# A change to a kernel

A Trainium2 kernel in raw Bass. Each change is traced through the code before it is run; then its result is given, and at the end why.

## The inputs

From the reference program:

~~~python
kernel_name = 'mk_adaln_ffn_d1_seqx_r4_c95fc1'
~~~

The reference program's inputs, by name, type and shape:

~~~text
x: float32 [32, 64, 1024]
itok_B_8_3872: int32 [32]
L0_cond_log_dt: float32 [64]
L0_cond_C: float32 [64, 64, 2]
L0_cond_log_A_real: float32 [64, 64]
L0_cond_A_imag: float32 [64, 64]
L0_cond_D: float32 [64]
L0_ffn_gate_qweight: int32 [128, 2752]
L0_ffn_gate_scales: float16 [8, 2752]
L0_ffn_gate_zeros: int32 [8, 344]
L0_ffn_up_qweight: int32 [128, 2752]
L0_ffn_up_scales: float16 [8, 2752]
L0_ffn_up_zeros: int32 [8, 344]
L0_ffn_down_qweight: int32 [344, 1024]
L0_ffn_down_scales: float16 [22, 1024]
L0_ffn_down_zeros: int32 [22, 128]
~~~

## The kernel

This version passes the check below. Parts that the changes do not touch are left out, as marked.

~~~python
from contextlib import ExitStack
import numpy as np
import concourse.bass as bass
from concourse import mybir
F32 = mybir.dt.float32
F32R = mybir.dt.float32r
F16 = mybir.dt.float16
BF16 = mybir.dt.bfloat16
I32 = mybir.dt.int32
U16 = mybir.dt.uint16
ALU = mybir.AluOpType
ACT = mybir.ActivationFunctionType
P = 128
B, H, L = 32, 64, 1024
NS = 64
HID, INTER, PACK, GROUP = 1024, 2752, 8, 128
KT = L // P
HG = 4
NG = H // HG
# ... lines 20 to 23 left out
HALF = TOK // 2
HALF_G = NG // 2
KPAD = L + P
TRING = 8
G = 8
NT = 22
TAIL = NT - 1
M_TAIL = INTER - TAIL * P
TILES = 2 * NT
NH = HID // P
ROWS = G * NT
LAG = 11
QRING = 4
TURN_AT, TURN_STEP = 181, 8
# ... lines 38 to 65 left out
def chunk_begun_at(g):
    return next((c for c, (h0, n) in enumerate(CHUNKS) if c >= 2 and h0 // HG - 4 == g), None)
class Count:
    def __init__(self, sem):
        self.sem, self.n = sem, 0
    def inc(self, ins):
        ins.then_inc(self.sem, 1)
# ... lines 73 to 75 left out
def is_tail(tau):
    return tau % NT == TAIL
def full_before(tau):
    return tau - tau // NT
def turns_before(n):
    return sum(TURN_AT + TURN_STEP * j < n for j in range(4))
# ... lines 82 to 91 stand in the diff
def load_order():
    order = [("g", 0), ("u", 0), ("d", 0), ("g", 1), ("u", 1)]
    for tau in range(1, TILES):
        order += [("g", tau + 1)] * (tau + 1 < TILES)
        order += [("u", up_after(tau))] * (up_after(tau) is not None)
# ... lines 97 to 102 stand in the diff
                  ctab, stab, ident_in, out):
    kpad = nc.dram_tensor("kernel_padded", (H, KPAD), F32, kind="Internal").ap()
    rows_back = nc.dram_tensor("rows_backwards", (2, HID // PACK, INTER), I32, kind="Internal").ap()
    zscr = nc.dram_tensor("zeros_plus_one", (3, ROWS, P), BF16, kind="Internal").ap()
    with ExitStack() as ctx:
        def sb(name, shape, dt=F32):
            return ctx.enter_context(nc.sbuf_tensor(name, shape, dt))
        def sem(name):
            return ctx.enter_context(nc.semaphore(name))
        pair = [ctx.enter_context(nc.psum_tensor(f"pair{i}", [P, 2, 512], F32)) for i in range(4)]
        bank = [pair[i // 2][:, i % 2, :] for i in range(8)]
        xs = sb("xs", [P, 2, KT, HALF], F32R)
        ratio = sb("ratio", [P, 2, ROWS])
# ... lines 116 to 121 stand in the diff
                return over.enter_context(nc.sbuf_tensor(name, shape, dt))
            u_all = sbo("u_all", [P, NG, KT, P])
            toep = sbo("toep", [P, TRING, L])
            (e_r, e_l, th_r, th_l, turns, s_r, p_1, p_2) = (
                sbo(n, [P, HC, 32]) for n in ("e_r", "e_l", "th_r", "th_l", "turns", "s_r", "p_1", "p_2"))
            right, left = th_r, th_l
# ... lines 128 to 134 stand in the diff
                logs = sbe("logs", [H, 1 + NS])
                exps = sbe("exps", [H, 1 + NS])
                power = sbe("power", [H, 1 + NS])
# ... lines 138 to 146 left out
            with ExitStack() as once:
                par_h = once.enter_context(nc.sbuf_tensor("par_h", [H, 4, 2, NS], F32))
# ... lines 149 to 162 left out
        o16 = sb("o16", [P, NH, HALF], F16)
        x_fin = sb("x_fin", [P, 4, HID])
        acc = sb("acc", [P, NH, HALF])
        sil = sb("sil", [P, 2, 512])
        mid_h = sb("mid_h", [P, 2, HALF], F32R)
# ... lines 168 to 172 left out
        z_in = [sb(f"z_in{i}", [P, G, P], BF16) for i in range(2)]
# ... lines 174 to 176 left out
        ai_loaded, c_loaded, d_loaded = sem("ai_loaded"), sem("c_loaded"), sem("d_loaded")
        tab_in, ident_in_sb, lens_in = sem("tab_in"), sem("ident_in_sb"), sem("lens_in")
        x_loaded = [sem(f"x_loaded{i}") for i in range(NG)]
        logs_in, u_all_ready = sem("logs_in"), sem("u_all_ready")
        t_loaded = [sem(f"t_loaded{i}") for i in range(TRING)]
        k_stored, zero_stored, const_ready = sem("k_stored"), sem("zero_stored"), sem("const_ready")
        dve_step = sem("dve_step")
        f_args, f_done = sem("f_args"), sem("f_done")
        par_ready, par_turned = sem("par_ready"), sem("par_turned")
        lr_ready, k_mm, k_sb_ready = sem("lr_ready"), sem("k_mm"), sem("k_sb_ready")
        d_clear, rows_back_in = sem("d_clear"), sem("rows_back_in")
# ... lines 188 to 193 stand in the diff
        conv_ps = [bank[2:4], bank[4:6]]
        k_ps, par_ps = bank[6], bank[7]
        s_ps = bank[0:2]
# ... lines 197 to 211 stand in the diff
            return u_all[:, g].rearrange("p c r -> p (c r)")
        def x_slot(hf, tt):
            if hf == 1 and tt >= 4:
                return q_in[tt - 4][:].rearrange("p g n -> p (g n)").bitcast(F32)
            return x_fin[:, tt % 4, :]
        block = ctx.enter_context(nc.Block())
        @block.sync
        def _(sp):
# ... lines 220 to 224 left out
            sp.dma_start(ident[:], ident_in).then_inc(ident_in_sb, 16)
# ... lines 226 to 247 left out
            def load_rows():
                sp.wait_ge(rows_clear, 2)
                for m, s in ((0, gs), (1, us)):
# ... lines 251 to 254 left out
                    sp.dma_start(s_rows[5 * G:6 * G, 0, 1, M_TAIL * m:M_TAIL * m + M_TAIL],
                                 bass.AP(s.tensor, TAIL * P, [[INTER, G], [1, M_TAIL]])).then_inc(rows_in, 16)
# ... lines 257 to 260 left out
                for m, z in ((0, gz), (1, uz)):
# ... lines 262 to 265 left out
                    sp.dma_start(z_rows[5 * G:6 * G, 0, 1, zw // 2 * m:zw // 2 * m + zw // 2],
                                 bass.AP(z.tensor, TAIL * zw, [[row, G], [1, zw // 2]])).then_inc(rows_in, 16)
# ... lines 268 to 283 left out
            def load_weights(m, tau):
                nonlocal loads
                hf, t = divmod(tau, NT)
                assert load_at(m, tau) == loads
                slot = loads % QRING
                if loads >= QRING:
                    sp.wait_ge(centered, loads - QRING + 1)
# ... lines 291 to 308 left out
                else:
                    e = "gu".index(m)
# ... lines 311 to 315 left out
                sp.dma_start(z_in[slot][:].rearrange("p g n -> p (g n)"),
                             bass.AP(zscr.tensor, ("gud".index(m) * ROWS + G * t) * P, [[0, P], [1, G * P]])
                             ).then_inc(q_loaded[slot], 16)
            for g in range(NG - 2):
                if chunk_begun_at(g - 2) is not None:
# ... lines 321 to 326 stand in the diff
                    load_weights("u", 0)
                load_toeplitz(g + 2)
# ... lines 329 to 335 stand in the diff
                                     z_one[0:n, :, part, :]).then_inc(z_stored, 16)
            def load_x(hf, tt):
                sp.dma_start(x_slot(hf, tt), x_rows(hf * HALF_G + tt)).then_inc(x_fin_in[tt if hf else tt % 4], 16)
            def store_out(hf, tt):
# ... lines 340 to 345 stand in the diff
            for tau in range(1, TILES):
                if tau + 1 < TILES:
                    load_weights("g", tau + 1)
                if up_after(tau) is not None:
                    load_weights("u", up_after(tau))
                load_weights("d", tau)
                if tau == NT + 1:
                    sp.wait_ge(x2_split, KT)
                    for tt in range(4):
                        load_x(0, tt)
                if NT + 3 <= tau < NT + 7:
                    for tt in range(2 * (tau - NT - 3), 2 * (tau - NT - 3) + 2):
# ... lines 358 to 364 stand in the diff
                            load_x(0, tt + 2)
            for tt in range(4):
                sp.wait_ge(out_stored[tt], 16 * 2)
            for tt in range(4):
                load_x(1, tt)
            sp.wait_ge(centered, loads)
# ... lines 371 to 380 stand in the diff
        @block.gpsimd
        def _(pool):
            pool.memset(d_row[:], 0.0).then_inc(d_clear, 1)
# ... lines 384 to 388 left out
            for g in range(HALF_G):
                pool.wait_ge(x1_cast, g + 1)
                here = slice(P * g, P * g + P)
                pool.tensor_tensor(xs[:, 1, :, here], y_nat[:, g % 2], xs[:, 0, :, here].bitcast(F32), ALU.subtract
                                   ).then_inc(x1_split, 1)
            def split_mid(tau):
                n = M_TAIL if is_tail(tau) else P
                pool.wait_ge(mid_done, tau + 1)
                if tau >= 2:
                    pool.wait_ge(down_mm, down_at(tau - 2, NH - 1) + 1)
                whole = sil[0:n].rearrange("p a b -> p (a b)")
                pool.tensor_copy(mid_h[0:n, tau % 2], whole).then_inc(midh_done, 1)
                pool.wait_ge(midh_done, tau + 1)
                low = mid_h[M_TAIL:P, tau % 2] if is_tail(tau) else mid_l[:, tau % 2]
                pool.tensor_tensor(low, whole, mid_h[0:n, tau % 2].bitcast(F32), ALU.subtract).then_inc(midl_done, 1)
                if is_tail(tau):
                    pool.wait_ge(midl_done, tau + 1)
            def split_x2(kt):
                pool.wait_ge(x2_cast, kt + 1)
                pool.tensor_tensor(xs[:, 1, kt, :], y2[:, kt, :], xs[:, 0, kt, :].bitcast(F32), ALU.subtract
                                   ).then_inc(x2_split, 1)
# ... lines 410 to 417 stand in the diff
                split_mid(tau)
                if tau == TAIL:
                    for kt in range(4, KT):
                        split_x2(kt)
                    for hid in range(3):
                        cast_out(hid)
# ... lines 424 to 429 stand in the diff
            act.copy(ident16[:], ident[:]).then_inc(ident16_ready, 1)
            def functions_first(i):
# ... lines 432 to 434 left out
                elif i == 1:
# ... lines 436 to 444 left out
            def functions_right(c):
                n = CHUNKS[c][1]
                act.wait_ge(f_args, c * 5 + 6)
                act.activation(s_r[:, 0:n], s_r[:, 0:n], ACT.Sin).then_inc(f_done, 1)
# ... lines 449 to 454 left out
            def take_turned(g):
                for k in range(2):
                    act.wait_ge(u_turned, 2 * g + k + 1)
                    act.copy(u_all[:, g, 4 * k:4 * k + 4, :].rearrange("p c (h b) -> p c h b", h=HG),
                             turn_ps[k].rearrange("p (c b h) -> p c h b", c=4, h=HG)).then_inc(u_all_ready, 1)
            take_turned(0)
            functions_first(0)
            take_turned(1)
            functions_first(1)
            functions_first(2)
            for g in range(2, 7):
                take_turned(g)
            functions_exp(0)
# ... lines 468 to 486 stand in the diff
            act.activation(warm[:], tab[:, 0:1], ACT.Silu)
            def scale_gate(tau, g):
                hf, t = divmod(tau, NT)
                for tb in range(2):
                    act.wait_ge(gate_mm, 2 * (G * tau + g) + tb + 1)
                    act.activation(gate_ps[:, tb, :], gate_ps[:, tb, :], ACT.Copy,
                                   scale=ratio[:, 0, G * t + g:G * t + g + 1]).then_inc(gate_scaled, 1)
            def take_gate(tau):
                hf, t = divmod(tau, NT)
                if tau:
                    act.wait_ge(midl_done, tau)
                n, to = (M_TAIL, P - M_TAIL) if t == TAIL else (P, 0)
                for tb in range(2):
                    act.wait_ge(gate_mm, 2 * (G * tau + G - 1) + tb + 1)
                    act.activation(sil[to:to + n, tb, :], gate_ps[0:n, tb, :], ACT.Silu,
# ... lines 502 to 508 stand in the diff
            for tau in range(TILES):
                for g in range(G):
# ... lines 511 to 513 left out
                        take_gate(tau)
                    if tau == TAIL:
# ... lines 516 to 524 stand in the diff
            def do(*steps):
                for ins in steps:
# ... lines 527 to 531 left out
            def times(out_, a_, b_):
                return dve.tensor_tensor(out_, a_, b_, ALU.mult)
# ... lines 534 to 592 left out
            for n in range(2):
                dve.tensor_copy(par_h[:, 0, n, :], are[:]).then_inc(par_ready, 1)
                dve.tensor_copy(par_h[:, 1, n, :], aim[:]).then_inc(par_ready, 1)
                dve.tensor_scalar(par_h[:, 2, n, :], t1[:], 2.0, None, ALU.mult).then_inc(par_ready, 1)
                dve.tensor_scalar(par_h[:, 3, n, :], t3[:], 2.0, None, ALU.mult).then_inc(par_ready, 1)
# ... lines 598 to 604 left out
            def arguments(c):
# ... lines 606 to 609 left out
                dve.tensor_tensor(e_r[:, 0:n], wide(0, c), exponents(C_B, c), ALU.mult).then_inc(f_args, 1)
                dve.tensor_tensor(e_l[:, 0:n], wide(0, c), exponents(C_A, c), ALU.mult).then_inc(f_args, 1)
# ... lines 612 to 624 left out
            def reduce_left(c):
# ... lines 626 to 630 left out
                dve.sem_inc(f_args, 2)
            def combine(c):
# ... lines 633 to 639 left out
                dve.tensor_tensor(left[:, 0:n], a, e_l[:, 0:n], ALU.mult).then_inc(lr_ready, 1)
            def take_kernel(c):
# ... lines 642 to 647 left out
                dve.tensor_tensor(k_sb[:, 0:n, 31:32], k_sb[:, 0:n, 31:32], d_piece, ALU.add).then_inc(k_sb_ready, 1)
            def take_conv(g):
                if 2 <= g < HALF_G:
                    dve.wait_ge(x1_split, g - 1)
                for k in range(2):
                    here = 0 if g < HALF_G else P * (g - HALF_G)
                    rows = y_nat[:, g % 2] if g < HALF_G else y2[:]
                    dve.wait_ge(conv_mm, g * HG + 2 * k + 2)
                    dve.tensor_tensor(
# ... lines 657 to 659 left out
                        ALU.mult).then_inc(y_ready, 1)
            def unpack_rows():
# ... lines 662 to 670 left out
                do(dve.tensor_scalar(s_none[:], s_rows[:, 0:2], 0.0, TINY, ALU.is_equal, ALU.mult))
                dve.tensor_copy(s_full[:, 2], s_rows[:, 2]).then_inc(s_ready, 1)
                dve.tensor_tensor(s_full[:, 0:2], s_rows[:, 0:2], s_none[:], ALU.add).then_inc(s_ready, 1)
            def take_scales():
# ... lines 675 to 678 left out
                by_group = [v.rearrange("p m (t g) -> p (m t) g", g=G) for v in (ratio[:], s_turn[:, 0:2], s_inv)]
                do(dve.tensor_tensor(by_group[0][:, :, 0:G - 1], by_group[1][:, :, 0:G - 1], by_group[2][:, :, 1:G],
# ... lines 681 to 686 stand in the diff
                slot = loads % QRING
                dve.wait_ge(q_loaded[slot], q_due[slot])
# ... lines 689 to 692 left out
            def shift(m, tau):
                parts = (1 if m == "d" else G) * (1 + is_tail(tau)) + 1
                q_due[loads % QRING] += 16 * parts
                shift_weights(m)
            def center(m, tau):
                slot = (loads - 1) % QRING
                if tau >= 2 and m == "g":
                    dve.wait_ge(gate_mm, 2 * G * (tau - 1))
                if m == "u" and full_before(tau) >= 2:
                    dve.wait_ge(up_mm, 2 * G * (full_before(tau) - 1))
                if tau >= 2 and m == "d":
                    dve.wait_ge(down_mm, down_at(tau - 2, NH - 1) + 1)
                dve.wait_ge(q_shifted, loads)
                to, q, z = w[m][(full_before(tau) if m == "u" else tau) % 2][:], q_in[slot][:], z_in[slot][:]
                if m == "d":
                    q, z = q.rearrange("p g n -> p (g n)"), z.rearrange("p g n -> p (g n)")
# ... lines 709 to 724 stand in the diff
                ps = down_ps[at % 2][:].rearrange("p a b -> p (a b)")
                scale = s_down[:, NH * t + hid:NH * t + hid + 1]
# ... lines 727 to 745 stand in the diff
            arguments(0)
            reduce_right(0)
# ... lines 748 to 760 left out
            for g in range(NG):
                if chunk_begun_at(g - 2) is not None:
                    take_kernel(chunk_begun_at(g - 2))
                if chunk_begun_at(g) is not None:
                    arguments(chunk_begun_at(g))
                    reduce_right(chunk_begun_at(g))
                if chunk_begun_at(g - 1) is not None:
# ... lines 768 to 776 stand in the diff
                if g in (13, 14):
                    shift("gu"[g - 13], 0)
# ... lines 779 to 805 stand in the diff
                        if g == 2:
                            center("g", tau + 1)
                    if up_after(tau) is not None:
                        if g == 3:
                            shift("u", up_after(tau))
                        if g == 4:
                            center("u", up_after(tau))
                    if tau == TILES - 1:
                        if g == 1:
                            shift("d", tau)
                        if g == 2:
                            center("d", tau)
                    elif not is_tail(tau):
                        if g == 5:
# ... lines 820 to 830 stand in the diff
            def turn(g):
                for k in range(2):
                    if k == 0:
                        pe.wait_ge(x_loaded[g], 16)
                    if g:
                        pe.wait_ge(u_all_ready, 2 * g + k - 1)
                    for c in range(4 * k, 4 * k + 4):
                        mm = pe.transpose(turn_ps[k][:, P * (c % 4):P * (c % 4) + P], x_in(g)[:, P * c:P * c + P],
                                          ident[:])
                    mm.then_inc(u_turned, 1)
# ... lines 841 to 843 left out
            for v in range(4):
                mm = pe.transpose(par_ps[:, v * H:(v + 1) * H], par_h[:, v, :, :].rearrange("p n s -> p (n s)"),
                                  ident[0:H, 0:H])
            mm.then_inc(par_turned, 1)
            for g in range(6, 10):
                turn(g)
            def multiply_kernel(c):
# ... lines 851 to 853 left out
                for h in range(CHUNKS[c][1]):
                    mm = pe.matmul(k_ps[0:32, 32 * h:32 * h + 32], left[:, h, :], right[:, h, :],
                                   start=True, stop=True)
                mm.then_inc(k_mm, 1)
            def convolve(hc, q):
                g, half_ = hc * 4 + q, q % 2
                for hh in range(HG):
# ... lines 861 to 867 left out
                    if hh == 0:
                        pe.wait_ge(u_all_ready, 2 * g + 2)
# ... lines 870 to 872 left out
                    for d in range(KT):
                        mm = pe.matmul(
                            conv_ps[half_][k][:, base + B * d:base + 256],
                            toep[:, slot, P * (KT - 1 - d):P * (KT - d)],
                            u_all[:, g, 0:KT - d, B * hh:B * hh + B],
                            start=(d == 0), stop=(d == KT - 1))
# ... lines 879 to 896 stand in the diff
                if g == 0:
# ... lines 898 to 908 stand in the diff
                        mm = pe.matmul(gate_ps[:, tb, :], w["g"][tau % 2][:, g, :],
                                       xs[:, part, g, 512 * tb:512 * tb + 512],
                                       start=g == 0 and part == 0, stop=part == 1, skip_group_check=g > 0)
                    mm.then_inc(gate_mm, 1)
            def up(tau, g):
                if g == 0:
                    pe.wait_ge(centered, load_at("u", tau) + 1)
                    if tau > 1:
                        pe.wait_ge(mid_done, tau)
# ... lines 918 to 925 stand in the diff
                                       start=g == 0 and part == 0, stop=part == 1, skip_group_check=g > 0)
                    mm.then_inc(up_mm, 1)
            def down(tau, hid):
                at = down_at(tau, hid)
                if hid == 0:
                    pe.wait_ge(centered, load_at("d", tau) + 1)
                    pe.wait_ge(midl_done, tau + 1)
                if at == 0:
                    pe.wait_ge(y_ready, 2 * NG)
                if at >= 2:
                    pe.wait_ge(down_taken, at - 1)
                parts = (mid_h,) if is_tail(tau) else (mid_h, mid_l)
                for tb in range(2):
                    for part, mid in enumerate(parts):
                        mm = pe.matmul(down_ps[at % 2][:, tb, :], w["d"][tau % 2][:, P * hid:P * hid + P],
# ... lines 941 to 950 stand in the diff
                    to = down_ps[at % 2][:, i, :].bitcast(F16)
                    for hid in range(NH):
                        mm = pe.transpose(to[:, P * hid:P * hid + P],
                                          o16[:, hid, P * (2 * j + i):P * (2 * j + i) + P], ident16[:])
                mm.then_inc(down_mm, 1)
# ... lines 956 to 973 stand in the diff
        "L0_ffn_down_qweight", "L0_ffn_down_scales", "L0_ffn_down_zeros"]
def kernel(**inputs):
# ... lines 976 to 991 left out
~~~

## The check

Each version is built for the chip and then run in the instruction-level simulator with its race detector on. The run must end, and the outputs must be finite and agree with the reference within bounds. A version can fail by a data race, a semaphore race, a deadlock, NaN or inf, wrong values, a read of memory that it has not written, or a refusal by the build. The simulator fills memory that was never written with NaN and refuses most reads of bytes that still belong to an earlier tile.

## Change 1, to the kernel above

~~~diff
--- before.py
+++ after.py
@@ -82,10 +82,8 @@
 def down_at(tau, hid):
     n = NH * tau + hid
     return n + turns_before(n)
-def turn_at(hf, j):
-    if hf == 0:
-        return TURN_AT + TURN_STEP * j + 1 + j
-    return NH * TILES + 4 + j
+def turn_at(j):
+    return TURN_AT + TURN_STEP * j + 1 + j
 def up_after(tau):
     nxt = tau + 2 if is_tail(tau + 1) else tau + 1
     return None if is_tail(tau) or nxt >= TILES else nxt
@@ -97,6 +95,13 @@
         order += [("d", tau)]
     return order
 LOAD_ORDER = load_order()
+LAST = TILES - 1
+BY_POOL = (0, 3, 5, 7, 9, 11, 13)
+THROUGH_PE = (0, 1, 2, 3, 6, 7)
+def pool_before(e):
+    return sum(v < e for v in BY_POOL)
+def dve_before(e):
+    return e - pool_before(e)
 def load_at(m, tau):
     return LOAD_ORDER.index((m, tau))
 def build_program(nc, x, itok, log_dt, C, log_A, A_imag, D, gq, gs, gz, uq, us, uz, dq, ds, dz,
@@ -116,6 +121,7 @@
         s_down = sb("s_down", [P, ROWS])
         shifts = sb("shifts", [P, 2], I32)
         ident16 = sb("ident16", [P, P], F16)
+        ident = sb("ident", [P, P])
         warm = sb("warm", [P, 1])
         with ExitStack() as over:
             def sbo(name, shape, dt=F32):
@@ -128,7 +134,6 @@
             k_sb = sbo("k_sb", [32, HC, 32])
             par = sbo("par", [P, 4, H])
             zero = sbo("zero", [H, P])
-            ident = sbo("ident", [P, P])
             with ExitStack() as early:
                 def sbe(name, shape, dt=F32):
                     return early.enter_context(nc.sbuf_tensor(name, shape, dt))
@@ -188,6 +193,7 @@
         u_turned, conv_mm, y_ready = sem("u_turned"), sem("conv_mm"), sem("y_ready")
         x1_cast, x1_split = sem("x1_cast"), sem("x1_split")
         rows_clear, rows_in, s_ready, s_turned = sem("rows_clear"), sem("rows_in"), sem("s_ready"), sem("s_turned")
+        scales_ready = sem("scales_ready")
         z_ready, z_stored, shifts_in, ident16_ready = (
             sem("z_ready"), sem("z_stored"), sem("shifts_in"), sem("ident16_ready"))
         turn_ps = bank[0:2]
@@ -197,15 +203,28 @@
         q_loaded = [sem(f"q_loaded{i}") for i in range(QRING)]
         q_shifted, centered = sem("q_shifted"), sem("centered")
         gate_mm, gate_scaled, up_mm, up_scaled = sem("gate_mm"), sem("gate_scaled"), sem("up_mm"), sem("up_scaled")
+        first_up_scaled = sem("first_up_scaled")
+        narrow_first = sem("narrow_first")
         mid_done, midh_done, midl_done = sem("mid_done"), sem("midh_done"), sem("midl_done")
         down_mm, down_taken = sem("down_mm"), sem("down_taken")
         x2_cast, x2_split = sem("x2_cast"), sem("x2_split")
-        o16_done = [sem("o16_done0"), sem("o16_done1")]
+        o16_done = sem("o16_done")
         x_fin_in = [sem(f"x_fin_in{i}") for i in range(8)]
+        last_mid, last_high, last_low = sem("last_mid"), sem("last_high"), sem("last_low")
+        last_mm, last_taken = sem("last_mm"), sem("last_taken")
+        last_scaled, last_summed = sem("last_scaled"), sem("last_summed")
+        sum_mm, sum_copied = sem("sum_mm"), sem("sum_copied")
+        last_turned, last_added = sem("last_turned"), sem("last_added")
         out_ready, out_stored = sem("out_ready"), [sem(f"out_stored{i}") for i in range(4)]
         gate_ps, down_ps = pair[0], [pair[1], pair[2]]
         def up_ps(tau):
             return pair[3] if tau else pair[1]
+        def last_ps(e):
+            return (pair[3], pair[0])[e // 2 % 2][:, e % 2, :]
+        def last_turn_ps(tt):
+            return pair[3][:, tt % 2, :].bitcast(F16)
+        def scaled(e):
+            return z_in[pool_before(e) % 2][:].rearrange("p g n -> p (g n)").bitcast(F32)
         def x_rows(g):
             return bass.AP(x.tensor, g * (HG * L), [[H * L, B], [L, HG], [1, L]])
         def x_in(g):
@@ -321,6 +340,7 @@
                     store_kernels(chunk_begun_at(g - 2))
                 if g == NG - 4:
                     sp.wait_ge(k_mm, NCH)
+                    sp.wait_ge(x1_split, HALF_G)
                     sp.wait_ge(z_stored, 32)
                     sp.wait_ge(rows_back_in, 16 * 32)
                     load_weights("g", 0)
@@ -329,7 +349,7 @@
                 if g < 8:
                     for r in (2 * g, 2 * g + 1):
                         turn_rows(r)
-                if g == 5:
+                if g == 7:
                     sp.wait_ge(z_ready, 1)
                     for part, n in ((0, P), (1, ROWS - P)):
                         sp.dma_start(zscr[:, P * part:P * part + n, :].rearrange("m r n -> r m n"),
@@ -340,6 +360,7 @@
                 dst = bass.AP(out.tensor, (hf * HALF_G + tt) * (HG * L), [[H * L, B], [L, HG], [1, L]])
                 sp.dma_start(dst, x_slot(hf, tt)).then_inc(out_stored[tt % 4], 16)
             sp.wait_ge(x1_split, HALF_G)
+            sp.wait_ge(scales_ready, 1)
             load_weights("d", 0)
             load_weights("g", 1)
             load_weights("u", 1)
@@ -358,7 +379,7 @@
                         if tt % 2 == 0:
                             sp.wait_ge(out_ready, tt // 2 + 1)
                         else:
-                            sp.wait_ge(down_taken, turn_at(0, tt // 2) + 1)
+                            sp.wait_ge(down_taken, turn_at(tt // 2) + 1)
                         store_out(0, tt)
                         if 2 <= tt < 6:
                             sp.wait_ge(out_stored[tt - 2], 16)
@@ -371,10 +392,10 @@
             for tt in range(4, HALF_G):
                 load_x(1, tt)
             for tt in range(HALF_G):
-                if tt % 2 == 0:
-                    sp.wait_ge(out_ready, 4 + tt // 2 + 1)
+                if tt in THROUGH_PE:
+                    sp.wait_ge(sum_copied, 2 * (THROUGH_PE.index(tt) + 1))
                 else:
-                    sp.wait_ge(down_taken, turn_at(1, tt // 2) + 1)
+                    sp.wait_ge(last_added, tt - 3)
                 store_out(1, tt)
             for tt in range(4):
                 sp.wait_ge(out_stored[tt], 16 * 4)
@@ -410,8 +431,8 @@
             def cast_out(hid):
                 pool.wait_ge(x2_split, KT)
                 pool.wait_ge(down_taken, down_at(TAIL, hid) + 1)
-                pool.tensor_copy(o16[:, hid, :], acc[:, hid, :]).then_inc(o16_done[0], 1)
-            for tau in range(TILES):
+                pool.tensor_copy(o16[:, hid, :], acc[:, hid, :]).then_inc(o16_done, 1)
+            for tau in range(LAST):
                 if tau == TAIL:
                     for kt in range(4):
                         split_x2(kt)
@@ -424,6 +445,12 @@
                 if tau == NT:
                     for hid in range(3, NH):
                         cast_out(hid)
+            for e in BY_POOL:
+                tb, hid = divmod(e, NH)
+                here = slice(512 * tb, 512 * tb + 512)
+                pool.wait_ge(last_scaled, pool_before(e) + 1)
+                pool.wait_ge(down_taken, down_at(LAST - 1, hid) + 1)
+                pool.tensor_tensor(o16[:, hid, here], scaled(e), acc[:, hid, here], ALU.add).then_inc(last_summed, 1)
         @block.scalar
         def _(act):
             act.wait_ge(ident_in_sb, 16)
@@ -468,19 +495,20 @@
             take_turned(7)
             functions_right(0)
             functions_left(0)
-            for g in range(8, 14):
+            for g in range(8, 13):
                 take_turned(g)
             functions_exp(1)
-            take_turned(14)
             functions_right(1)
             functions_left(1)
-            take_turned(15)
             for g in range(NG):
                 if chunk_begun_at(g) is not None:
                     functions_exp(chunk_begun_at(g))
-                    functions_right(chunk_begun_at(g))
                 if chunk_begun_at(g - 1) is not None:
                     functions_left(chunk_begun_at(g - 1))
+                if g < 3:
+                    take_turned(13 + g)
+                if chunk_begun_at(g) is not None:
+                    functions_right(chunk_begun_at(g))
                 if g < HALF_G:
                     act.wait_ge(y_ready, 2 * g + 2)
                     act.copy(xs[:, 0, :, P * g:P * g + P], y_nat[:, g % 2]).then_inc(x1_cast, 1)
@@ -502,7 +530,7 @@
                                    scale=ratio[0:n, 0, G * t + G - 1:G * t + G]).then_inc(gate_scaled, 1)
             def scale_up(tau, g):
                 hf, t = divmod(tau, NT)
-                for tb in range(2):
+                for tb in range(2 if tau else 1):
                     act.wait_ge(up_mm, 2 * (G * full_before(tau) + g) + tb + 1)
                     act.activation(up_ps(tau)[:, tb, :], up_ps(tau)[:, tb, :], ACT.Copy,
                                    scale=ratio[:, 1, G * t + g:G * t + g + 1]).then_inc(up_scaled, 1)
@@ -516,9 +544,29 @@
                         act.copy(xs[:, 0, g, :], y2[:, g, :]).then_inc(x2_cast, 1)
                     if g < G - 1 and not is_tail(tau):
                         scale_up(tau, g)
-            for hid in range(NH):
-                act.wait_ge(down_taken, down_at(TILES - 1, hid) + 1)
-                act.copy(o16[:, hid, :], acc[:, hid, :]).then_inc(o16_done[1], 1)
+            def scale_last(e):
+                hid = e % NH
+                act.wait_ge(last_mm, e + 1)
+                if pool_before(e) >= 2:
+                    act.wait_ge(last_summed, pool_before(e) - 1)
+                act.activation(scaled(e), last_ps(e), ACT.Copy, scale=s_down[:, NH * TAIL + hid:NH * TAIL + hid + 1]
+                               ).then_inc(last_scaled, 1)
+            def copy_sum(tt):
+                act.wait_ge(sum_mm, THROUGH_PE.index(tt) + 1)
+                for i in range(2):
+                    act.copy(x_slot(1, tt)[:, 512 * i:512 * i + 512], down_ps[tt % 2][:, i, :]).then_inc(sum_copied, 1)
+            act.wait_ge(down_mm, down_at(LAST - 2, NH - 1) + 1)
+            for tb in range(2):
+                act.wait_ge(last_mid, tb + 1)
+                act.copy(mid_h[0:M_TAIL, LAST % 2, 512 * tb:512 * tb + 512], sil[0:M_TAIL, tb]).then_inc(last_high, 1)
+            for e in BY_POOL:
+                scale_last(e)
+                if e == 11:
+                    copy_sum(0)
+                if e == 13:
+                    copy_sum(1)
+            for tt in THROUGH_PE[2:]:
+                copy_sum(tt)
         @block.vector
         def _(dve):
             step = Count(dve_step)
@@ -681,6 +729,7 @@
                                      ALU.mult),
                    dve.tensor_copy(by_group[0][:, :, G - 1:G], by_group[1][:, :, G - 1:G]),
                    dve.tensor_copy(s_down[:], s_turn[:, 2]))
+                dve.sem_inc(scales_ready, 1)
             loads = 0
             def shift_weights(m):
                 nonlocal loads
@@ -709,16 +758,23 @@
                 dve.tensor_tensor(to, q, z, ALU.subtract).then_inc(centered, 1)
             def multiply(tau):
                 hf, t = divmod(tau, NT)
-                dve.wait_ge(gate_scaled, 2 * G * (tau + 1))
                 if t == TAIL:
                     n0 = P - M_TAIL
-                    dve.scalar_tensor_tensor(out=sil[0:M_TAIL], in0=gate_ps[n0:P],
-                                             scalar=ratio[n0:P, 0, G * t + G - 1:G * t + G], in1=sil[n0:P],
-                                             op0=ALU.mult, op1=ALU.mult).then_inc(mid_done, 1)
+                    for tb in range(2):
+                        dve.wait_ge(gate_scaled, 2 * G * (tau + 1) - 1 + tb)
+                        dve.scalar_tensor_tensor(out=sil[0:M_TAIL, tb], in0=gate_ps[n0:P, tb],
+                                                 scalar=ratio[n0:P, 0, G * t + G - 1:G * t + G], in1=sil[n0:P, tb],
+                                                 op0=ALU.mult, op1=ALU.mult
+                                                 ).then_inc(mid_done if tb else narrow_first, 1)
                 else:
+                    dve.wait_ge(gate_scaled, 2 * G * (tau + 1))
                     dve.wait_ge(up_mm, 2 * G * (full_before(tau) + 1))
                     dve.scalar_tensor_tensor(out=sil[:], in0=up_ps(tau)[:], scalar=ratio[:, 1, G * t + G - 1:G * t + G],
                                              in1=sil[:], op0=ALU.mult, op1=ALU.mult).then_inc(mid_done, 1)
+            def scale_first_up(g):
+                dve.wait_ge(up_mm, 2 * g + 2)
+                dve.tensor_scalar(up_ps(0)[:, 1, :], up_ps(0)[:, 1, :], ratio[:, 1, g:g + 1], None, ALU.mult
+                                  ).then_inc(first_up_scaled, 1)
             def take_down(tau, hid):
                 hf, t = divmod(tau, NT)
                 at = down_at(tau, hid)
@@ -727,19 +783,43 @@
                 dve.wait_ge(down_mm, at + 1)
                 if t == 0:
                     if hf == 1:
-                        dve.wait_ge(o16_done[0], hid + 1)
+                        dve.wait_ge(o16_done, hid + 1)
                     dve.tensor_scalar(acc[:, hid, :], ps, scale, None, ALU.mult).then_inc(down_taken, 1)
                 else:
                     dve.wait_ge(down_taken, down_at(tau - 1, hid) + 1)
                     dve.scalar_tensor_tensor(out=acc[:, hid, :], in0=ps, scalar=scale, in1=acc[:, hid, :],
                                              op0=ALU.mult, op1=ALU.add).then_inc(down_taken, 1)
-            def finish(hf, j):
-                at = turn_at(hf, j)
+            def multiply_last(tb):
+                n0, r0 = P - M_TAIL, G * TAIL + G - 1
+                dve.wait_ge(gate_scaled, 2 * G * TILES - 1 + tb)
+                dve.scalar_tensor_tensor(out=sil[0:M_TAIL, tb], in0=gate_ps[n0:P, tb], scalar=ratio[n0:P, 0, r0:r0 + 1],
+                                         in1=sil[n0:P, tb], op0=ALU.mult, op1=ALU.mult).then_inc(last_mid, 1)
+            def split_last(tb):
+                here = slice(512 * tb, 512 * tb + 512)
+                dve.wait_ge(last_high, tb + 1)
+                dve.tensor_tensor(mid_h[M_TAIL:P, LAST % 2, here], sil[0:M_TAIL, tb],
+                                  mid_h[0:M_TAIL, LAST % 2, here].bitcast(F32), ALU.subtract).then_inc(last_low, 1)
+                dve.wait_ge(last_low, tb + 1)
+            def take_last(e):
+                tb, hid = divmod(e, NH)
+                here = slice(512 * tb, 512 * tb + 512)
+                dve.wait_ge(last_mm, e + 1)
+                dve.wait_ge(down_taken, down_at(LAST - 1, hid) + 1)
+                dve.scalar_tensor_tensor(out=o16[:, hid, here], in0=last_ps(e),
+                                         scalar=s_down[:, NH * TAIL + hid:NH * TAIL + hid + 1], in1=acc[:, hid, here],
+                                         op0=ALU.mult, op1=ALU.add).then_inc(last_taken, 1)
+            def finish_last(tt):
+                dve.wait_ge(last_turned, tt - 3)
+                dve.wait_ge(x_fin_in[tt], 16)
+                to = x_slot(1, tt)
+                dve.tensor_tensor(to, last_turn_ps(tt), to, ALU.add).then_inc(last_added, 1)
+            def finish(j):
+                at = turn_at(j)
                 dve.wait_ge(down_mm, at + 1)
                 for i in range(2):
                     tt = 2 * j + i
-                    dve.wait_ge(x_fin_in[tt if hf else tt % 4], 48 if hf and tt < 4 else 16 if hf else 16 * (tt // 4 + 1))
-                    to = x_slot(hf, tt)
+                    dve.wait_ge(x_fin_in[tt % 4], 16 * (tt // 4 + 1))
+                    to = x_slot(0, tt)
                     dve.tensor_tensor(to, down_ps[at % 2][:, i, :].bitcast(F16), to, ALU.add
                                       ).then_inc(out_ready if i == 0 else down_taken, 1)
             dve.wait_ge(tab_in, 16)
@@ -768,9 +848,9 @@
                     reduce_left(chunk_begun_at(g - 1))
                     combine(chunk_begun_at(g - 1))
                 take_conv(g)
-                if g == 3:
+                if g == 6:
                     unpack_rows()
-                if g == 5:
+                if g == 11:
                     take_scales()
                 if g == 13:
                     dve.wait_ge(shifts_in, 16)
@@ -779,27 +859,31 @@
                     center("gu"[g - 13], 0)
             for tau in range(TILES):
                 for g in range(G):
-                    if g == 0 and tau:
+                    if g == 0 and tau and tau != NT:
                         multiply(tau - 1)
+                    if g == G - 1 and tau == TAIL:
+                        multiply(tau)
+                    if g == G - 1 and tau == LAST:
+                        multiply_last(0)
+                        multiply_last(1)
                     n = G * tau + g - LAG
                     if n >= 0:
                         take_down(n // NH, n % NH)
-                    if TURN_AT <= n < TURN_AT + 4 * TURN_STEP and (n - TURN_AT) % TURN_STEP == 0:
-                        finish(0, (n - TURN_AT) // TURN_STEP)
-                    if tau == 0:
-                        if g == 1:
-                            shift("d", 0)
-                            center("d", 0)
-                        if g == 2:
-                            shift("g", 1)
-                            center("g", 1)
-                        if g == 3:
-                            shift("u", 1)
-                            center("u", 1)
-                        continue
-                    if g == 0 and tau == NT:
+                    if g == G - 1 and tau == TAIL:
                         shift("d", TAIL)
                         center("d", TAIL)
+                    if TURN_AT <= n < TURN_AT + 4 * TURN_STEP and (n - TURN_AT) % TURN_STEP == 0:
+                        finish((n - TURN_AT) // TURN_STEP)
+                    if tau == 0:
+                        if g < G - 1:
+                            scale_first_up(g)
+                        if g < 6:
+                            m, at = (("d", 0), ("g", 1), ("u", 1))[g // 2]
+                            if g % 2 == 0:
+                                shift(m, at)
+                            else:
+                                center(m, at)
+                        continue
                     if tau + 1 < TILES:
                         if g == 1:
                             shift("g", tau + 1)
@@ -820,11 +904,17 @@
                             shift("d", tau)
                         if g == 6:
                             center("d", tau)
-            multiply(TILES - 1)
-            for n in range(G * TILES - LAG, G * TILES):
-                take_down(n // NH, n % NH)
-            for j in range(4):
-                finish(1, j)
+            take_down(LAST - 1, NH - 3)
+            dve.wait_ge(down_mm, down_at(LAST - 2, NH - 1) + 1)
+            split_last(0)
+            split_last(1)
+            take_down(LAST - 1, NH - 2)
+            take_down(LAST - 1, NH - 1)
+            for e in range(2 * NH):
+                if e not in BY_POOL:
+                    take_last(e)
+            for tt in (4, 5):
+                finish_last(tt)
         @block.tensor
         def _(pe):
             pe.wait_ge(ident_in_sb, 16)
@@ -879,18 +969,21 @@
                     mm.then_inc(conv_mm, 1)
             def turn_scales():
                 pe.wait_ge(s_ready, 2)
+                pe.wait_ge(u_all_ready, 2 * NG)
                 for m in range(3):
                     to = s_ps[m // 2][:, 256 * (m % 2):256 * (m % 2) + ROWS]
                     pe.transpose(to[:, 0:P], s_full[:, m, 0, :], ident[:])
                     mm = pe.transpose(to[:, P:ROWS], s_full[0:ROWS - P, m, 1, :], ident[0:ROWS - P, 0:ROWS - P])
                 mm.then_inc(s_turned, 1)
             multiply_kernel(0)
-            for g in range(10, NG):
+            for g in range(10, 13):
                 turn(g)
             for hc in range(NG // 4):
                 for q in range(4):
                     convolve(hc, q)
-                    if 4 * hc + q == 4:
+                    if 4 * hc + q < 3:
+                        turn(13 + q)
+                    if 4 * hc + q == 7:
                         turn_scales()
             def gate(tau, g):
                 hf, t = divmod(tau, NT)
@@ -898,11 +991,11 @@
                     pe.wait_ge(centered, load_at("g", tau) + 1)
                     if tau == 0:
                         pe.wait_ge(x1_split, HALF_G)
-                    if tau and is_tail(tau - 1):
-                        pe.wait_ge(mid_done, tau)
                 if tau == NT:
                     pe.wait_ge(x2_split, g + 1)
                 for tb in range(2):
+                    if g == 0 and tau == NT:
+                        pe.wait_ge(mid_done if tb else narrow_first, tau if tb else 1)
                     if G * tau + g:
                         pe.wait_ge(gate_scaled, 2 * (G * tau + g) - 1 + tb)
                     for part in range(2):
@@ -918,8 +1011,12 @@
                     if tau == 0:
                         pe.wait_ge(y_ready, 2 * NG - 2)
                 for tb in range(2):
-                    if g:
-                        pe.wait_ge(up_scaled, 2 * ((G - 1) * full_before(tau) + g) - 1 + tb)
+                    if g and tau:
+                        pe.wait_ge(up_scaled, 2 * ((G - 1) * full_before(tau) + g) - 1 + tb - (G - 1))
+                    elif g and tb == 0:
+                        pe.wait_ge(up_scaled, g)
+                    elif g:
+                        pe.wait_ge(first_up_scaled, g)
                     for part in range(2):
                         mm = pe.matmul(up_ps(tau)[:, tb, :], w["u"][full_before(tau) % 2][:, g, :],
                                        xs[:, part, g, 512 * tb:512 * tb + 512],
@@ -941,10 +1038,49 @@
                                        mid[:, tau % 2, 512 * tb:512 * tb + 512],
                                        start=part == 0, stop=part == len(parts) - 1)
                 mm.then_inc(down_mm, 1)
-            def turn_out(hf, j):
-                at = turn_at(hf, j)
+            def down_last(e):
+                tb, hid = divmod(e, NH)
+                if hid == 0:
+                    pe.wait_ge(last_low, tb + 1)
+                if e == 0:
+                    pe.wait_ge(centered, load_at("d", LAST) + 1)
+                if e == 2:
+                    pe.wait_ge(last_mid, 2)
+                if e >= 4 and e - 4 in BY_POOL:
+                    pe.wait_ge(last_scaled, pool_before(e - 4) + 1)
+                elif e >= 4:
+                    pe.wait_ge(last_taken, dve_before(e - 4) + 1)
+                pe.matmul(last_ps(e), w["d"][LAST % 2][:, P * hid:P * hid + P],
+                          mid_h[:, LAST % 2, 512 * tb:512 * tb + 512], start=True, stop=True).then_inc(last_mm, 1)
+            def rows_first(tt):
+                at = THROUGH_PE.index(tt)
+                if at < 2:
+                    pe.wait_ge(down_taken, down_at(LAST - 1, NH - 2 + tt) + 1)
+                else:
+                    pe.wait_ge(sum_copied, 2 * (at - 1))
+                pe.wait_ge(x_fin_in[tt], 48 if tt < 4 else 16)
+                for i in range(2):
+                    pe.matmul(down_ps[tt % 2][:, i, :], ident[:], x_slot(1, tt)[:, 512 * i:512 * i + 512],
+                              start=True, stop=True)
+            def taken_before(e):
+                pe.wait_ge(last_taken, dve_before(e))
+                pe.wait_ge(last_summed, pool_before(e))
+            def rows_second(tt):
+                taken_before(NH if tt < 4 else 2 * NH)
+                for hid in range(NH):
+                    mm = pe.matmul(down_ps[tt % 2][:, hid // 4, P * (hid % 4):P * (hid % 4) + P],
+                                   o16[:, hid, P * tt:P * tt + P], ident16[:], start=False, stop=True,
+                                   skip_group_check=True)
+                mm.then_inc(sum_mm, 1)
+            def turn_last(tt):
+                taken_before(2 * NH)
+                for hid in range(NH):
+                    mm = pe.transpose(last_turn_ps(tt)[:, P * hid:P * hid + P], o16[:, hid, P * tt:P * tt + P], ident16[:])
+                mm.then_inc(last_turned, 1)
+            def turn_out(j):
+                at = turn_at(j)
                 if j == 0:
-                    pe.wait_ge(o16_done[hf], NH)
+                    pe.wait_ge(o16_done, NH)
                     pe.wait_ge(ident16_ready, 1)
                 pe.wait_ge(down_taken, at - 1)
                 for i in range(2):
@@ -956,18 +1092,45 @@
             pe.wait_ge(k_sb_ready, NCH)
             for tau in range(TILES):
                 for g in range(G):
-                    gate(tau, g)
                     n = G * tau + g - LAG
-                    if n >= 0:
+                    if tau == NT and g == 0:
                         down(n // NH, n % NH)
+                        gate(tau, g)
+                    else:
+                        gate(tau, g)
+                        if n >= 0:
+                            down(n // NH, n % NH)
                     if TURN_AT <= n < TURN_AT + 4 * TURN_STEP and (n - TURN_AT) % TURN_STEP == 0:
-                        turn_out(0, (n - TURN_AT) // TURN_STEP)
+                        turn_out((n - TURN_AT) // TURN_STEP)
                     if not is_tail(tau):
                         up(tau, g)
-            for n in range(G * TILES - LAG, G * TILES):
-                down(n // NH, n % NH)
-            for j in range(4):
-                turn_out(1, j)
+            down(LAST - 1, NH - 3)
+            down(LAST - 1, NH - 2)
+            for e in range(4):
+                down_last(e)
+            down(LAST - 1, NH - 1)
+            rows_first(0)
+            down_last(4)
+            down_last(5)
+            rows_first(1)
+            for e in range(6, 12):
+                down_last(e)
+            rows_second(0)
+            down_last(12)
+            down_last(13)
+            rows_second(1)
+            down_last(14)
+            down_last(15)
+            rows_first(2)
+            rows_second(2)
+            rows_first(3)
+            rows_second(3)
+            turn_last(4)
+            turn_last(5)
+            rows_first(6)
+            rows_second(6)
+            rows_first(7)
+            rows_second(7)
 _INS = ["x", "itok_B_8_3872", "L0_cond_log_dt", "L0_cond_C", "L0_cond_log_A_real", "L0_cond_A_imag", "L0_cond_D",
         "L0_ffn_gate_qweight", "L0_ffn_gate_scales", "L0_ffn_gate_zeros",
         "L0_ffn_up_qweight", "L0_ffn_up_scales", "L0_ffn_up_zeros",
~~~

### Trace

1. Hunks in order.
   - `turn_at` loses `hf`; `LAST=43`, `BY_POOL`, `THROUGH_PE` and counting helpers appear.
   - `ident` moves to the persistent buffers.
   - New semaphores: `scales_ready`, `first_up_scaled`, `narrow_first`, the `last_*` set, `sum_mm`, `sum_copied`. `o16_done` becomes single.
   - `last_ps` uses pair 3 and pair 0, `last_turn_ps` uses pair 3, `scaled` uses `z_in[0:2]`.
   - SP: `x1_split` and `scales_ready` waits before loads, the z store moves from g 5 to 7, output waits change.
   - Pool: stops at tau 42, then adds seven pieces.
   - ACT: turns 13 to 15 move into the loop, `scale_up(0)` does one bank, a new tail is added.
   - DVE: the narrow multiply is split, `scale_first_up` is added, `unpack_rows`, `take_scales` and load steps move, a new tail is added.
   - PE: turns and `turn_scales` move, `gate`/`up` waits change, a new tail is added.

2. Can the moved turns deadlock? PE runs `turn(13+q)` after `convolve(q)`, q=0..2. `turn(13)` waits `u_all_ready` 25+k, and ACT finishes `take_turned(12)` (count 26) before its loop. ACT at g=0 blocks on PE's `convolve(0)`, whose chunk 0 and 1 functions ACT issued earlier. `functions_right(2)` now follows `take_turned(13)`. DVE needs it for g=1, and `take_conv(0)` comes before that. ACT's `functions_left` at g=1 precedes `take_turned(14)`. No cycle shows; lines 861 to 867, where later chunks are multiplied, are left out.

3. Banks 0 and 1 serve both `turn_ps` and `s_ps`. `turn_scales` waits `u_all_ready, 2 * NG` = 32, so ACT has read every turn. Its `s_ready` comes from DVE after `take_conv(6)`, and PE has already issued convolve 7. DVE takes scales at g=11. `gate(0,0)` overwrites the bank only after `centered`, raised at DVE g=13 or later. Ordered.

4. SP at g=7 waits `z_ready`, after `load_toeplitz(9)`; unpacking follows `take_conv(6)`, which needs nothing later. At g=12 `x1_split` 8 needs only convolutions up to 7. `scales_ready` is raised at DVE g=11 and SP waits after the loop. The raise is a sequencer increment, which the Trainium skill's PSUM page calls no completion signal by itself. It follows `do(...)`; that body (527 to 531) is left out but is the counter for `dve_step`.

5. `ident` persistent: the late buffers move 512 bytes against those of the `over` stack allocated after it. New overlap could need new waits; the added `x1_split` and `scales_ready` waits concern this. The full layout is left out, so neither the overlap nor the total can be formed. The loaded bytes are still guarded by `ident_in_sb`, on which PE waits.

6. tau 0: `up_ps(0)` is pair 1. ACT scales bank 0 after `up_mm` 2g+1, DVE bank 1 after 2g+2: different banks. PE then waits `up_scaled` g and `first_up_scaled` g. For tau 1, g 1, tb 0: 2*(7+1)-1-7 = 8, and ACT gives 7 for tau 0 plus 1. Right. DVE runs g 0..5 shifting d0, g1, u1, the load order. `multiply(0)` waits `up_mm` 16, which implies all seven scalings through PE's own waits.

7. Narrow tile 21: DVE `multiply(21)` at g=7 waits `gate_scaled` 351, then 352. ACT's `take_gate(21)` waits `midl_done` 21, from Pool's `split_mid(20)`, fed by `multiply(20)` at g=0. PE has issued `gate(21,7)` before `down(164)`, so no cycle. At tau 22 `multiply` is skipped, so `mid_done` stays one per tau. PE `gate(22,0)` waits `narrow_first` 1 for bank 0 and `mid_done` 22 for bank 1: both DVE reads are covered. `shift("d", 21)` after g(22) matches the order, since `up_after(21)` is None. `center` waits for `down` of tau 19, already past.

8. Last tile start. `multiply_last` waits `gate_scaled` 703 and 704. M_TAIL is 64, so inputs start at 64 and output at 0; one input is PSUM. ACT copies to `mid_h[0:64, 1]` after `down_mm` of tau 41, the last reader of slot 1. `split_last` has two SBUF inputs, both starting at partition 0, so the quadrant hazard of the VectorE page does not arise. PE waits `last_low`.

9. Order at the end. The DVE loop ends with n=340 (tau 42, hid 4), then 5, the splits, 6, 7. PE issues downs 5 and 6, `down_last` 0..3, down 7. Down 7 has at=347 and needs `down_taken` 346, which hid 5 gives. `take_down(42,6)` needs only down 6. No cycle. Could pair 3 still be read at e=0? Down of tau 42 waited `midl_done` 43, behind `multiply(42)`. Pair 0 at e=2 waits `last_mid` 2.

10. Ring of four banks. e=4 waits `last_scaled` 1; e=5 `last_taken` 1; e=6 2; e=7 `last_scaled` 2; e=8 `last_taken` 3 (pieces 1,2,4); e=12 5; e=13 `last_scaled` 5; e=14 `last_taken` 6; e=15 `last_scaled` 6. DVE's order 1,2,4,6,8,10,12,14,15 and ACT's 0,3,5,7,9,11,13 meet each. `scale_last(5)` waits `last_summed` 1 before reusing slot 0. `z_in` itself is free: `last_mm` 1 follows PE's wait on the final `centered`.

11. ACT's `copy_sum(0)` sits after e=11; PE runs `rows_second(0)` after `down_last(11)`, needing taken 4 and summed 4. ACT has issued pieces 0,3,5,7 by then. `copy_sum(1)` follows scale 13, and `rows_second(1)` follows `down_last(13)`. Both progress.

12. Sums in pair 1 and 2: `rows_first(0)` waits `down_taken` 347, index 346 being in pair 1; `rows_first(1)` 348. Each bank's fp32 identity product with `start=True` sets its bits, then `start=False` products add o16 transposed: `[token, hid]`, same shape as x. Reuse for tt=2,3,6,7 waits `sum_copied` 2,4,6,8, the copies of 0,1,2,3. As the PSUM page says, `first_mm` clears a whole bank, and here only one such write goes to each bank per row tile, so nothing is lost.

13. tt=4,5 transpose into pair 3 banks 0 and 1, last holding e=12,13. `taken_before(16)` asks 9 and 7, covering both reads. The outputs are 1024 fp16, 2 KiB each. `x_fin_in` 48 for tt<4 and 16 above match the loads. SP waits 2,4,6,8, `last_added` 1,2, then 10,12. `out_stored` ends at 64 each.

14. o16 is rewritten only after `finish` waited on the transposes of the first half; Pool inherits this through `down_taken`. Operands: Pool touches SBUF alone; ACT writes fp32 into `scaled`, 512 elements in 2 KiB.

15. Weighing: counts, banks and queue orders all close. The riskiest new access is the accumulation on `rows_first`, closed by `sum_copied` and `down_taken` waits. What remains open is the 512-byte layout shift with moved unpacking, whose lines are left out. The forecast is a pass, with a race from overlapping buffers as the main alternative.

Verdict before the run: it passes the check (chance of passing: 77 in 100).

### Result

The version passed the check. It also gave the right result on a Trainium2 chip.

## Why change 1 passed

A near version failed with a data race:

~~~text
RaceCondition: Single-core race (core 0)
WRITE(z_in2) without proper synchronization with prior op READ(s_turn) which is DVE instruction #278, but this WRITE is only synchronized with DVE instructions through #275. The current op is SDMA packets on HWDGE queue of SP (qSPDynamicHW) engines 0,1,2,3,4,5,6,7,8,9,10,11,12,13,14,15 (#164 on engine 0).
Prior Instruction I-4961 : DVE Reciprocal wait:S[dve_step]>=186 out=[dt.float32@s_none_set:[[512, 128], [1, 352]]] in=[dt.float32@s_turn_set:[[528, 128], [1, 352]]]  update:S[dve_step]++1
[cut]
~~~

From that version to this one:

~~~diff
--- before.py
+++ after.py
@@ -194,4 +194,5 @@
         x1_cast, x1_split = sem("x1_cast"), sem("x1_split")
         rows_clear, rows_in, s_ready, s_turned = sem("rows_clear"), sem("rows_in"), sem("s_ready"), sem("s_turned")
+        scales_ready = sem("scales_ready")
         z_ready, z_stored, shifts_in, ident16_ready = (
             sem("z_ready"), sem("z_stored"), sem("shifts_in"), sem("ident16_ready"))
@@ -360,4 +361,5 @@
                 sp.dma_start(dst, x_slot(hf, tt)).then_inc(out_stored[tt % 4], 16)
             sp.wait_ge(x1_split, HALF_G)
+            sp.wait_ge(scales_ready, 1)
             load_weights("d", 0)
             load_weights("g", 1)
@@ -728,4 +730,5 @@
                    dve.tensor_copy(by_group[0][:, :, G - 1:G], by_group[1][:, :, G - 1:G]),
                    dve.tensor_copy(s_down[:], s_turn[:, 2]))
+                dve.sem_inc(scales_ready, 1)
             loads = 0
             def shift_weights(m):
~~~

The easiest place to break is the handover of early bytes to the weight ring. Loads 0 and 1 are ("g", 0) and ("u", 0), so `load_weights("d", 0)` is load 2 and fills slot 2, `z_in2`.

The near version's message pairs that SP DMA write with a DVE Reciprocal reading `s_turn`. The Reciprocal belongs, likely, to `take_scales`, whose first lines are left out. The two buffers share bytes.

In the earlier kernel `take_scales()` ran at `g == 5`, before `take_conv(7)`, so `sp.wait_ge(x1_split, HALF_G)` covered it through `y_ready` and `x1_cast`. The change moves it to `g == 11`, after all eight groups that feed `x1_split`, and that wait says nothing about it. The message agrees that no wait before the write reached the read: the read is DVE #278, the write is ordered only through #275.

`dve.sem_inc(scales_ready, 1)` at the end of `take_scales`, with `sp.wait_ge(scales_ready, 1)` before the load, restores the order. The deciding rule, from the message, is that an SP DMA write needs a wait reaching the last DVE reader of its bytes.

The PSUM page says a sequencer-only increment does not signal completion. The line therefore rests on `do(...)` waiting for its steps; its body is left out. The simulator accepted the order, and the chip gave the right result.

The trace in hindsight. The forecast was right. Steps 4 and 5 came nearest: they named `scales_ready` and the layout shift. They never said which read it orders, that the first write at risk is slot 2, or that `x1_split` stopped covering the scales once they moved to g=11. Step 15 ranked a tail accumulation as riskiest and left the overlap open.

Recounted and right: 25+k against 26, 8 for `up_scaled`, 351 and 352, 703 and 704, index 347 with 346, the ring counts of step 10, and 9 and 7.

Steps 2, 4 and 5 rested on left-out lines. The result settles the layout doubt for this version; whether `do` waits for its last step stays unprinted.

To carry over. When a change moves a read of short-lived buffers later in an engine's program, recount whether the wait guarding the DMA into the reused bytes still reaches that read. If the new signal is a bare `sem_inc`, check that the reads before it have been waited for.
